# A change to a kernel

A Trainium2 kernel in raw Bass. Each change is traced through the code before it is run; then its result is given, and at the end why.

## The inputs

From the reference program:

~~~python
kernel_name = 'mk_gnn_ffn_d2_gnn_r8_2711c7'
~~~

The reference program's inputs, by name, type and shape:

~~~text
x: float32 [12500, 256]
src: int32 [212500]
dst: int32 [212500]
L0_gnn_W: float32 [256, 256]
L0_gnn_att_src: float32 [4, 64]
L0_gnn_att_dst: float32 [4, 64]
L0_gnn_bias: float32 [256]
L0_ffn_Wr: float32 [256, 8]
L0_ffn_br: float32 [8]
L0_ffn_W1: float32 [8, 256, 256]
L0_ffn_b1: float32 [8, 256]
L0_ffn_g1: float32 [8, 256]
L0_ffn_be1: float32 [8, 256]
L0_ffn_m1: float32 [8, 256]
L0_ffn_v1: float32 [8, 256]
L0_ffn_W2: float32 [8, 256, 256]
L0_ffn_b2: float32 [8, 256]
L0_ffn_g2: float32 [8, 256]
L0_ffn_be2: float32 [8, 256]
L0_ffn_m2: float32 [8, 256]
L0_ffn_v2: float32 [8, 256]
L0_ffn_Wo: float32 [8, 256, 256]
L0_ffn_bo: float32 [8, 256]
L1_gnn_W: float32 [256, 256]
L1_gnn_att_src: float32 [8, 32]
L1_gnn_att_dst: float32 [8, 32]
L1_gnn_bias: float32 [256]
L1_gnn_gamma: float32 [256]
L1_gnn_beta: float32 [256]
L1_ffn_W_gat: float32 [256, 16]
L1_ffn_att_src: float32 [4, 4]
L1_ffn_att_dst: float32 [4, 4]
L1_ffn_b_gat: float32 [16]
L1_ffn_ln_gamma: float32 [16]
L1_ffn_ln_beta: float32 [16]
L1_ffn_W1: float32 [4, 256, 512]
L1_ffn_b1: float32 [4, 512]
L1_ffn_W2: float32 [4, 512, 256]
L1_ffn_b2: float32 [4, 256]
L1_ffn_edge_index: int32 [2, 131072]
~~~

## The kernel

This version passes the check below. Parts that the changes do not touch are left out, as marked.

~~~python
from contextlib import ExitStack
import concourse.bass as bass
from concourse import mybir
ALU = mybir.AluOpType
ACT = mybir.ActivationFunctionType
AX = mybir.AxisListType
F32 = mybir.dt.float32
I32 = mybir.dt.int32
P = 128
NODES, DIM = 12500, 256
NB = -(-NODES // P)
CHUNK = 4
# ... lines 13 to 17 left out
NODE_BITS = 14
NODE_MASK = (1 << NODE_BITS) - 1
KEY = 1 << 29
END = (1 << 30) - (1 << 15)
# ... lines 22 to 26 left out
HALF = 8
BODY = 2 * HALF
LOT = 4
SPAN = 32
class Ctx:
    def __init__(self, nc, stage):
        self.nc, self.stage, self.stack, self.sems = nc, stage, ExitStack(), []
    def __enter__(self):
        self.stack.__enter__()
        return self
    def __exit__(self, *e):
        if e[0] is None and self.sems:
            self.nc.all_engine_barrier()
            self.nc.clear_and_free_semaphores(self.sems)
            self.nc.all_engine_barrier()
        return self.stack.__exit__(*e)
    def sb(self, name, shape, dt=F32):
        return self.stack.enter_context(self.nc.sbuf_tensor(f"{self.stage}_{name}", list(shape), dt))
    def ps(self, name, shape, dt=F32):
        return self.stack.enter_context(self.nc.psum_tensor(f"{self.stage}_{name}", list(shape), dt))
    def sem(self, name):
        self.sems.append(self.nc.alloc_semaphore(f"{self.stage}_{name}"))
        return self.sems[-1]
def loop(eng, start, stop):
    return eng.bass.Fori(start, stop, engines=(eng.engine,), hint_back_edge=True)
class Link:
    def __init__(self, eng, sem, base=0):
        self.eng, self.sem, self.base, self.n = eng, sem, base, 0
    def on(self, eng):
        self.eng = eng
        return self
    def __call__(self, ins):
        self.n += 1
        ins.then_inc(self.sem, 1)
        self.eng.wait_ge(self.sem, self.base + self.n)
def make_constants(nc, c):
    K = {
        "ident": c.sb("ident", [P, P]), "ones": c.sb("ones", [P, P]),
        "iota": c.sb("iota", [P, P]), "iotai": c.sb("iotai", [P, P], I32),
        "low": c.sb("low", [P, 1]), "eps": c.sb("eps", [P, 1]), "bneps": c.sb("bneps", [P, 1]),
    }
    filled, shaped = c.sem("filled"), c.sem("shaped")
    with nc.Block() as block:
        @block.gpsimd
        def _(pool):
            nc.gpsimd.memset(K["ident"][:, :], 0.0).then_inc(filled, 1)
            nc.gpsimd.memset(K["ones"][:, :], 1.0).then_inc(filled, 1)
            nc.gpsimd.memset(K["low"][:, :], LOW)
            nc.gpsimd.memset(K["eps"][:, :], LN_EPS)
            nc.gpsimd.memset(K["bneps"][:, :], BN_EPS)
            nc.gpsimd.iota(K["iotai"][:, :], [[1, P]], base=0, channel_multiplier=0).then_inc(shaped, 1)
            pool.wait_ge(filled, 2)
            nc.gpsimd.affine_select(out=K["ident"][:, :], in_=K["ident"][:, :], compare_op=ALU.not_equal, fill=1.0,
                                    base=0, pattern=[[-1, P]], channel_multiplier=1).then_inc(shaped, 1)
        @block.vector
        def _(dve):
            dve.wait_ge(shaped, 2)
            nc.vector.tensor_copy(K["iota"][:, :], K["iotai"][:, :])
    return K
def sort_keys(nc, K, name, src, dst, keys, tag, own, tables):
    M = keys[0].shape[1]
    LB, PB = M.bit_length() - 1, P.bit_length() - 1
    E = src.shape[0]
    full = E // P
    rest = E - full * P
    edges = full + (rest > 0)
    owned = NB if own else 0
    assert M == 1 << LB and edges + owned <= M and M % 512 == 0 and PB == 7
    shift = NODE_BITS + (1 if own else 0)
    live = lambda block: -(-(edges + owned) // block) * block
    Q = M // 512
    local = LB * (LB + 1) // 2
    ahead = lambda j: local + sum(i + LB for i in range(1, j))
    with Ctx(nc, name) as c:
        srci, dsti = c.sb("srci", [P, edges], I32), c.sb("dsti", [P, edges], I32)
        node, head = c.sb("node", [P, NB], I32), c.sb("head", [P, NB], I32)
        rowno, sign = c.sb("rowno", [P, 1], I32), c.sb("sign", [P, 1])
        across = [c.ps(f"across{q}", [P, 4, P]) for q in range(Q)]
        tables.place(c)
        assert tables.SLOTS == PB and tables.LOT == 8
# ... lines 107 to 112 stand in the diff
                return v[:, :, 0:1, :], v[:, :, 1:2, :]
            v = t.rearrange("c h (x i l) -> c (h x) i l", i=4, l=1 << (j - 1))
            return v[:, :, 0:4:3, :], v[:, :, 1:3, :]
        columns = lambda t, q: t[:, 512 * q:512 * q + 512].rearrange("c (h p) -> c h p", p=P)
        with nc.Block() as block:
            @block.sync
            def _(sp):
                for ap, t in ((src, srci), (dst, dsti)):
                    sp.dma_start(t[:, 0:full], ap[0:full * P].rearrange("(p c) -> p c", p=P)).then_inc(loaded, 16)
                    if rest:
                        sp.dma_start(t[0:rest, full:full + 1],
                                     ap[full * P:E].rearrange("(p c) -> p c", c=1)).then_inc(loaded, 16)
                tables.load(sp)
            @block.gpsimd
# ... lines 127 to 132 stand in the diff
                tt, ts = nc.vector.tensor_tensor, nc.vector.tensor_scalar
                link = Link(dve, made)
                now, n = 0, 0
                def exchange(view):
                    nonlocal now, n
                    if n:
                        dve.wait_ge(stepped, 2 * n)
                    low, high = view(keys[now])
                    to_low, to_high = view(keys[1 - now])
                    tt(to_low, low, high, ALU.min).then_inc(stepped, 1)
                    tt(to_high, low, high, ALU.max).then_inc(stepped, 1)
                    now, n = 1 - now, n + 1
                def mirrored(width, block):
                    def view(t):
                        v = t[:, 0:width].rearrange("p (b s) -> p b s", s=block)
                        return v[:, :, 0:block // 2], v[:, :, block // 2:block][:, :, ::-1]
                    return view
                def apart(width, step):
                    def view(t):
# ... lines 152 to 160 stand in the diff
                if own:
                    link(ts(head[:, :], node[:, :], shift, KEY, ALU.logical_shift_left, ALU.bitwise_or))
                    link(tt(bits(keys[0])[:, edges:edges + NB], head[:, :], node[:, :], ALU.bitwise_or))
                dve.wait_ge(loaded, 64 if rest else 32)
                for a, b, r in ((0, full, P), (full, edges, rest)):
                    if a < b:
                        link(ts(dsti[0:r, a:b], dsti[0:r, a:b], shift, tag, ALU.logical_shift_left, ALU.bitwise_or))
                        link(tt(bits(keys[0])[0:r, a:b], dsti[0:r, a:b], srci[0:r, a:b], ALU.bitwise_or))
                for t in keys:
                    link(ts(t[:, :], t[:, :], sign[:, 0:1], None, ALU.mult))
                for l in range(1, LB + 1):
                    width = min(M, live(max(256, 1 << l)))
                    exchange(mirrored(width, 1 << l))
                    for k in range(l - 2, -1, -1):
                        exchange(apart(width, 1 << k))
                    if l == LB - 2:
                        tables.count(dve, 0, 0)
                        tables.count(dve, 0, 1)
                tables.scale(dve, 0)
                own_moves = 0
                for j in range(1, PB + 1):
                    if j < PB:
                        tables.count(dve, j, 0)
                    for q in range(Q):
                        dve.wait_ge(turned, (j - 1) * 2 * Q + q + 1)
                        (keep, turn), (o_keep, o_turn) = flips(j, across[q][:, :, :]), flips(
                            j, columns(keys[1 - now], q))
                        nc.vector.tensor_copy(o_keep, keep).then_inc(moved, 1)
                        ts(o_turn, turn, -1.0, None, ALU.mult).then_inc(moved, 1)
                        own_moves += 2
                    now = 1 - now
                    dve.wait_ge(moved, own_moves)
                    for k in range(j - 1, -1, -1):
                        exchange(apart(M, 1 << k))
                    if j < PB:
                        tables.count(dve, j, 1)
                    for q in range(Q):
                        dve.wait_ge(turned, (j - 1) * 2 * Q + Q + q + 1)
                        nc.vector.tensor_copy(columns(keys[1 - now], q), across[q][:, :, :]).then_inc(moved, 1)
                        own_moves += 1
                    now = 1 - now
                    dve.wait_ge(moved, own_moves)
                    for k in range(LB - 1, -1, -1):
                        exchange(apart(M, 1 << k))
                        if k == LB // 2 and j < PB:
                            tables.scale(dve, j)
                dve.wait_ge(stepped, 2 * n)
                assert now == settled(M) and n == ahead(PB + 1)
            @block.scalar
            def _(act):
                tables.even(act)
            @block.tensor
            def _(pe):
                for j in range(1, PB + 1):
                    for there, at in ((0, place_of(LB, j)), (j, (place_of(LB, j) + 1 + j) % 2)):
                        pe.wait_ge(stepped, 2 * (ahead(j) + there))
                        for q in range(Q):
                            for h in range(4):
                                mm = nc.tensor.transpose(across[q][:, h, :],
                                                         keys[at][:, (4 * q + h) * P:(4 * q + h + 1) * P],
                                                         K["ident"][:, :])
                            mm.then_inc(turned, 1)
                    tables.multiply(pe, j - 1)
def place_of(LB, j):
    return (LB * (LB + 1) // 2 + sum(i + LB + 2 for i in range(1, j))) % 2
def settled(M):
    return place_of(M.bit_length() - 1, P.bit_length())
class FirstTables:
    SLOTS, LOT, STORES = 7, 8, 4
    def __init__(self, nc, K, name, xin, ws, table, ready):
        self.nc, self.K, self.name, self.ws, self.ready = nc, K, name, ws, ready
        self.xv, self.tv = (t.rearrange("(b p) d -> p b d", p=P) for t in (xin, table))
        self.N = table.shape[0] // P // 2
        self.pairs = [range(s * self.LOT, min(s * self.LOT + self.LOT, self.N)) for s in range(self.SLOTS)]
        assert self.pairs[-1].stop == self.N and len(self.pairs[-1]) > 0
        self.done = [p.stop for p in self.pairs]
    def place(self, c):
        L, C = self.LOT, self.ws.shape[2]
        self.x = [c.sb(f"x{s}", [P, 2, DIM]) for s in range(2 * L)]
        self.xn = [c.sb(f"xn{s}", [P, 2, DIM]) for s in range(L)]
        self.xT = [c.sb(f"xT{h}", [P, KC, 2, P]) for h in range(2)]
        self.rows = [c.sb(f"rows{s}", [P, 2, C]) for s in range(self.STORES)]
        self.stats = c.sb("stats", [P, 2 * L, 6])
        self.mv, self.sd, self.rstd, self.off = ([c.sb(f"{n}{h}", [P, 2 * L, w]) for h in range(2)]
                                                 for n, w in (("mv", 2), ("sd", 1), ("rstd", 1), ("off", 1)))
        self.xTp = [c.ps(f"xTp{h}", [P, KC, 2, P]) for h in range(2)]
        self.hp = [c.ps(f"hp{j}", [P, 512]) for j in range(2)]
        self.x_in = [c.sem(f"x_in{s}") for s in range(2 * L)]
        self.stored = [c.sem(f"stored{s}") for s in range(self.STORES)]
        (self.counted, self.var_ready, self.sd_ready, self.inverted, self.scaled, self.xn_ready, self.xT_ready,
         self.xT_copied, self.h_ready, self.h_copied) = (c.sem(n) for n in (
             "counted", "var_ready", "sd_ready", "inverted", "scaled", "xn_ready", "xT_ready", "xT_copied", "h_ready",
             "h_copied"))
# ... lines 254 to 361 left out
class RouterOrder:
    SLOTS, LOCAL, SEP, PIECES = 6, 4, 32, 7
    def __init__(self, nc, K, c, name, src, dst, sorted_keys, seps, firsts, start, count):
# ... lines 365 to 367 left out
        E = src.shape[0]
        M = self.M = E // P
        self.LB, self.PB = M.bit_length() - 1, P.bit_length() - 1
        assert E == P * M and M == 1 << self.LB and M == 2 * CHUNK * P and self.PB == 7
        SEP = self.SEP
        assert M == SEP * SEP and NB % self.PIECES == 0 and NB % 2 == 0
        self.chunks = self.LOCAL + 2 * self.PB
        words = c.sb(f"{name}words", [P, 4 * M])
        self.srci, self.dsti = (words[:, q * M:(q + 1) * M].bitcast(I32) for q in range(2))
        self.keys = [words[:, q * M:(q + 1) * M] for q in (3, 2)]
        self.rowno, self.sign = c.sb(f"{name}rowno", [P, 1], I32), c.sb(f"{name}sign", [P, 1])
# ... lines 379 to 386 left out
        (self.loaded, self.numbered, self.made, self.stepped, self.turn_ready, self.turned, self.moved, self.emptied,
         self.settled, self.kept, self.firsts_in, self.row_ready, self.seps_in, self.word_ready, self.words_in,
         self.ended, self.start_in) = (c.sem(name + n) for n in (
             "loaded", "numbered", "made", "stepped", "turn_ready", "turned", "moved", "emptied", "settled", "kept",
# ... lines 391 to 394 left out
    def keep(self, sp):
        sp.wait_ge(self.settled, 1)
        sp.dma_start(self.sorted_keys[0:1].rearrange("(p c) -> p c", p=1), self.lead[:, :]).then_inc(self.kept, 16)
        sp.dma_start(self.sorted_keys[1:1 + P * self.M].rearrange("(p c) -> p c", p=P),
                     self.keys[0][:, :].bitcast(I32)).then_inc(self.kept, 16)
        sp.dma_start(self.seps, self.sepc[:, :]).then_inc(self.kept, 16)
        with self.nc.allow_non_contiguous_dma("one word of each partition"):
            sp.dma_start(self.firsts.rearrange("(p c) -> p c", p=P), self.keys[0][:, 0:1]).then_inc(self.kept, 16)
# ... lines 403 to 408 left out
    def number(self):
        nc = self.nc
        nc.gpsimd.iota(self.rowno[:, :], [[0, 1]], base=0, channel_multiplier=1).then_inc(self.numbered, 1)
        nc.gpsimd.iota(self.target[:, :], [[P, NB]], base=1, channel_multiplier=1).then_inc(self.numbered, 1)
# ... lines 413 to 427 left out
    def turn(self, pe, banks, count):
        pe.wait_ge(self.turn_ready, count)
        for q, bank in enumerate(banks):
            for h in range(4):
                mm = self.nc.tensor.transpose(bank[:, h, :], self.keys[0][:, (4 * q + h) * P:(4 * q + h + 1) * P],
                                              self.K["ident"][:, :])
            mm.then_inc(self.turned, 1)
    def vector(self, dve, banks):
        nc, K, keys, M = self.nc, self.K, self.keys, self.M
        tt, ts = nc.vector.tensor_tensor, nc.vector.tensor_scalar
        link = Link(dve, self.made)
        stepped, moved, turned = self.stepped, self.moved, self.turned
        bits = lambda t: t[:, :].bitcast(I32)
# ... lines 441 to 461 left out
        nc.vector.memset(self.lead[:, :], END).then_inc(self.made, 1)
        nc.vector.memset(self.start[0:1, 0:1], 0.0).then_inc(self.made, 1)
        link.n = 2
        dve.wait_ge(self.made, 2)
        dve.wait_ge(self.numbered, 2)
        link(ts(self.target[:, :], self.target[:, :], NODE_BITS, KEY, ALU.logical_shift_left, ALU.bitwise_or))
        link(ts(self.rowno[:, :], self.rowno[:, :], 1, None, ALU.bitwise_and))
        link(nc.vector.tensor_copy(self.sign[:, :], self.rowno[:, :]))
        link(ts(self.sign[:, :], self.sign[:, :], -2.0, 1.0, ALU.mult, ALU.add))
        dve.wait_ge(self.loaded, 32)
        link(ts(self.dsti[:, :], self.dsti[:, :], NODE_BITS, KEY, ALU.logical_shift_left, ALU.bitwise_or))
        link(tt(bits(keys[1]), self.dsti[:, :], self.srci[:, :], ALU.bitwise_or))
        link(ts(keys[1][:, :], keys[1][:, :], self.sign[:, 0:1], None, ALU.mult))
        yield
        spent = 1
        for l in range(1, self.LB + 1):
            for k in range(l - 1, -1, -1):
                if k == l - 1:
                    exchange(*mirrored(keys[now], 1 << l), *mirrored(keys[1 - now], 1 << l))
                else:
                    exchange(*apart(keys[now], 1 << k), *apart(keys[1 - now], 1 << k))
# ... lines 483 to 485 left out
        assert now == 0
# ... lines 487 to 491 left out
        assert spent == self.SLOTS * self.LOCAL
        for j in range(1, self.PB + 1):
            now = j % 2
            for q, bank in enumerate(banks):
                dve.wait_ge(turned, turns + q + 1)
                (keep, turn), (o_keep, o_turn) = flips(j, bank[:, :, :]), flips(j, columns(keys[now], q))
# ... lines 498 to 501 left out
            for slot in range(1, 5):
                for k in range(j - max(2 * slot - 3, 0) - 1, max(j - 2 * slot, -1), -1):
                    exchange(*apart(keys[now], 1 << k), *apart(keys[1 - now], 1 << k))
                if slot == 4:
                    assert now == 0
# ... lines 507 to 509 left out
            for q, bank in enumerate(banks):
                dve.wait_ge(turned, turns + q + 1)
                nc.vector.tensor_copy(columns(keys[now], q), bank[:, :, :]).then_inc(moved, 1)
# ... lines 513 to 516 left out
            for k in range(self.LB - 1, -1, -1):
                exchange(*apart(keys[now], 1 << k), *apart(keys[1 - now], 1 << k))
                if k % 2 == 0 and k:
                    yield
            assert now == 0
# ... lines 522 to 524 left out
            else:
                link(nc.vector.tensor_copy(self.sepc[:, :], keys[0][:, ::self.SEP]))
# ... lines 527 to 536 left out
        assert self.PIECES < 2 * self.SLOTS
# ... lines 538 to 577 left out
class EdgeSums:
    G, LAG = 42, 1
    def __init__(self, nc, K, c, cols, H, F, table, sorted_keys, start, count, nodes, made, fill, rsum, endi, has):
# ... lines 581 to 587 left out
        assert self.REST > 0 and self.NG % 2 == 0
# ... lines 589 to 593 left out
        self.ad = c.sb("read", [P, most, H])
# ... lines 595 to 597 left out
        self.head0, self.base = c.sb("rehead0", [P, 1], I32), c.sb("rebase", [P, 1], I32)
# ... lines 599 to 601 left out
        (self.loaded, self.numbered, self.moved, self.ready, self.began_in, self.ad_in, self.piece, self.diff_ready,
         self.exp_ready, self.piece_done, self.kept) = (c.sem("re" + n) for n in (
             "loaded", "numbered", "moved", "ready", "began_in", "ad_in", "piece", "diff_ready", "exp_ready",
# ... lines 605 to 609 left out
        assert cols - -(-2 * (cols + 1) // X) >= 2 * self.G
# ... lines 611 to 619 left out
    def split_keys(self, dve):
        nc, cols, has, first, tmpn = self.nc, self.cols, self.has, self.first, self.tmpn
        dst, dstf, inner, before = self.dst, self.dstf, self.lone, self.run
        link = Link(dve, self.ready)
        ts, tt, copy = nc.vector.tensor_scalar, nc.vector.tensor_tensor, nc.vector.tensor_copy
# ... lines 625 to 627 left out
        link(ts(self.src[:, :], dst[:, 1:cols + 1], NODE_MASK, None, ALU.bitwise_and))
        link(ts(dst[:, :], dst[:, :], NODE_BITS, NODE_MASK, ALU.arith_shift_right, ALU.bitwise_and))
# ... lines 630 to 636 left out
        dve.wait_ge(self.numbered, 1)
        link(copy(self.goal[:, :], self.base[:, :]))
# ... lines 639 to 645 left out
        link(nc.vector.scalar_tensor_tensor(out=tmpn[:, :], in0=self.start[:, :], scalar=-1.0,
                                            in1=self.count[:, :], op0=ALU.add, op1=ALU.add))
        link(ts(tmpn[:, :], tmpn[:, :], 0.0, None, ALU.max))
        link(copy(self.endi[:, :], tmpn[:, :]))
        assert link.n == self.SPLIT
    def span(self, g):
        return (g * self.G, self.G if g < self.NG else self.REST)
    def fetch(self, pool):
        nc, G = self.nc, self.G
        nc.gpsimd.iota(self.base[:, :], [[0, 1]], base=0, channel_multiplier=self.cols).then_inc(self.numbered, 1)
# ... lines 656 to 679 left out
    def highs(self, dve, g, col, n, landed):
        nc, H, W, X = self.nc, self.H, self.W, self.X
        tt, ts, scan = nc.vector.tensor_tensor, nc.vector.tensor_scalar, nc.vector.tensor_tensor_scan
        link = Link(dve, self.piece, g * (self.HIGHS + self.SUMS))
# ... lines 684 to 696 left out
        link(nc.vector.scalar_tensor_tensor(out=score, in0=score, scalar=SLOPE, in1=score, op0=ALU.mult, op1=ALU.max))
# ... lines 698 to 707 left out
        assert link.n == self.HIGHS
    def sums(self, dve, g, col, n):
        nc, H, W, D = self.nc, self.H, self.W, self.D
        link = Link(dve, self.piece, g * (self.HIGHS + self.SUMS) + self.HIGHS)
# ... lines 712 to 724 left out
        assert link.n == self.SUMS
# ... lines 726 to 814 left out
def edge_layout(nc, K, name, keys, cols, sorted_keys, lay):
    M = keys.shape[1]
# ... lines 817 to 819 left out
    with Ctx(nc, name) as c:
        lead = c.sb("lead", [1, 1], I32)
        spread, below = c.sb("spread", [P, P]), c.sb("below", [P, M])
# ... lines 823 to 825 left out
        rows = c.sb("rows", [P, M])
# ... lines 827 to 842 left out
        (numbered, spread_ready, spread_turned, kept, row_ready, row_in, pos_ready, win_in, masks_ready, ready, turned,
         taken, stored, ch) = (c.sem(n) for n in (
             "numbered", "spread_ready", "spread_turned", "kept", "row_ready", "row_in", "pos_ready", "win_in",
# ... lines 846 to 851 left out
        with nc.Block() as block:
            @block.sync
            def _(sp):
                sp.dma_start(sorted_keys[1:1 + P * M].rearrange("(p c) -> p c", p=P), keys[:, :].bitcast(I32))\
# ... lines 856 to 869 left out
            def _(pool):
                nc.gpsimd.iota(blockno[:, :], [[0, 1]], base=0, channel_multiplier=1).then_inc(numbered, 1)
                nc.gpsimd.iota(tilei[:, :], [[1, KB]], base=0, channel_multiplier=KB).then_inc(numbered, 1)
# ... lines 873 to 882 left out
            def _(dve):
                link = Link(dve, ch)
                tt, ts, stt = nc.vector.tensor_tensor, nc.vector.tensor_scalar, nc.vector.scalar_tensor_tensor
                link(nc.vector.memset(lead[:, :], END))
                link(nc.vector.tensor_copy(spread[:, :], keys[:, 0:1].to_broadcast([P, P])))
                dve.sem_inc(spread_ready, 1)
                dve.wait_ge(numbered, 2)
# ... lines 890 to 895 left out
                link(ts(at[:, :], row[:, :], float(M), None, ALU.mult))
# ... lines 897 to 931 left out
                link(ts(dsti[:, :, :], win[:, :, :], NODE_BITS + 1, NODE_MASK, ALU.arith_shift_right, ALU.bitwise_and))
                link(nc.vector.tensor_copy(dstf[:, :, :], dsti[:, :, :]))
                link(ts(win[:, :, :], win[:, :, :], NODE_MASK, None, ALU.bitwise_and))
# ... lines 935 to 961 left out
def sum_messages(nc, K, name, tiles, H, table, lay, acc, arena, beside):
    W, R, D, G, T = DIM + H, DIM + 2 * H, DIM // H, H // 4, SPAN
    N = tiles // T
    LOTS, LEAD, BANKS, RING = T // LOT, 4, 4, 4
    HEAD = T // 2
    STEPS = 19
    WC, AC = slice(DIM, DIM + H), slice(DIM, DIM + 2 * H)
    assert tiles % T == 0 and N % 2 == 0 and H % 4 == 0 and T % BANKS == 0 and LOTS % RING == 0
    with Ctx(nc, name) as c:
# ... lines 971 to 977 left out
        to = [c.sb(f"to{q}", [P, LOT, P]) for q in range(RING)]
# ... lines 979 to 996 left out
        with nc.Block() as block:
# ... lines 998 to 1048 left out
            def _(act):
                def rows_to(a, k, q, turn):
# ... lines 1051 to 1053 left out
                    for u in range(LOT):
                        ab = nc.scalar.activation(to[s][:, u, :], K["iota"][:, :], ACT.Abs,
# ... lines 1056 to 1094 left out
            def _(pe):
# ... lines 1096 to 1123 left out
                def early(a, k):
                    for u in range(HEAD):
# ... lines 1126 to 1128 left out
                def both(b, a, k):
                    turn_in(k)
                    for u in range(HEAD, T):
                        if u == HEAD + 15:
# ... lines 1133 to 1142 left out
                for u in range(HEAD, T):
                    add_up(1, N - 1, u)
            @block.vector
            def _(dve):
# ... lines 1147 to 1234 left out
                            op0=ALU.add, op1=ALU.add).then_inc(weighed, 1)
                    elif s == 12:
                        done(14)
                        stt(out=wide(score[:, :, :, :]), in0=wide(score[:, :, :, :]), scalar=SLOPE,
                            in1=wide(score[:, :, :, :]), op0=ALU.mult, op1=ALU.max).then_inc(weighed, 1)
                        stt(out=fixc[:, :], in0=fixc[:, :], scalar=SLOPE, in1=fixc[:, :], op0=ALU.mult, op1=ALU.max)\
                            .then_inc(weighed, 1)
                    elif s == 13:
                        done(16)
                        tt(low[:, :, :], score[:, 0, :, :], score[:, 1, :, :], ALU.subtract).then_inc(weighed, 1)
                        tt(fixc[:, :], fixc[:, :], score[:, 1, :, 0], ALU.subtract).then_inc(weighed, 1)
                    elif s == 14:
                        done(18)
                        ts(fixc[:, :], fixc[:, :], FLOOR, None, ALU.max).then_inc(weighed, 1)
                    elif s == 17:
                        dve.wait_ge(fix_exp, k + 1)
                        ts(fix[0:1, :], fix[0:1, :], -1.0, None, ALU.add).then_inc(fix_ready, 1)
                def blocks(a, u, n):
                    _, b = nc.values_load_multi_w_load_instructions(
                        blk[a][0:1, u:u + n], engines=[mybir.EngineType.DVE], min_val=0, max_val=NB - 1)
                    return b
                def message(a, k, u):
                    if u == 0:
                        dve.wait_ge(exp_ready, k + 1)
                    m = slot[a][:, u, 0:DIM].rearrange("p (h d) -> p h d", h=H)
                    tt(m, m, slot[a][:, u, WC].unsqueeze(2).to_broadcast([P, H, D]), ALU.mult).then_inc(msg_ready, 1)
                def add(k, u, b):
                    row = acc[:, bass.ds(b, 1), :].rearrange("p a c -> p (a c)")
                    dve.wait_ge(added, k * T + u + BANKS)
                    if u == 0:
                        dve.wait_ge(fixed, k + 1)
                        part = row[:, 0:DIM].rearrange("p (h d) -> p h d", h=H)
                        stt(out=part, in0=fixp[:, 0:H].unsqueeze(2).to_broadcast([P, H, D]), scalar=1.0, in1=part,
                            op0=ALU.add, op1=ALU.mult)
                        stt(out=row[:, WC], in0=fixp[:, 0:H], scalar=1.0, in1=row[:, WC],
                            op0=ALU.add, op1=ALU.mult).then_inc(corrected, 1)
                        dve.wait_ge(corrected, k + 1)
                    dve.wait_ge(summed, k * T + u + 1 + RING * LOT)
                    tt(row, row, sump[u % BANKS][:, 0:W], ALU.add).then_inc(added, 1)
                def early(a, k):
                    for u in range(HEAD):
                        message(a, k, u)
                        if u == 1:
                            weigh(17, a, k, None)
                        if u == LEAD:
                            b = blocks(a, 0, 2 * LOT)
                        elif u == LEAD + 2 * LOT:
                            b = blocks(a, 2 * LOT, LOT)
                        if u >= LEAD:
                            add(k, u - LEAD, b[(u - LEAD) % (2 * LOT)])
                def both(o, a, k, turn):
                    b = blocks(o, HEAD - LEAD, 2 * LOT)
                    for s in range(HEAD):
                        weigh(s, a, k, turn)
                        message(o, k - 1, HEAD + s)
                        if s == 2 * LOT:
                            b = blocks(o, HEAD - LEAD + 2 * LOT, 2 * LOT)
                        add(k - 1, HEAD - LEAD + s, b[s % (2 * LOT)])
                    b = blocks(o, T - LEAD, LOT)
                    for u in range(LEAD):
                        message(a, k, u)
                        if u == 1:
                            weigh(17, a, k, None)
                        add(k - 1, T - LEAD + u, b[u])
                    b = blocks(a, 0, 2 * LOT)
                    for u in range(LEAD, HEAD):
                        message(a, k, u)
                        if u == LEAD + 2 * LOT:
                            b = blocks(a, 2 * LOT, LOT)
                        add(k, u - LEAD, b[(u - LEAD) % (2 * LOT)])
                nc.vector.memset(acc[:, :, :], 0.0).then_inc(added, BANKS)
                nc.vector.memset(passb[:, :, T:T + 1], LOW).then_inc(cleared, 1)
                nc.vector.memset(over[:, 0, :, T:T + 1], LOW).then_inc(cleared, 1)
                nc.vector.memset(over[:, 1, :, T:T + 1], 0.0).then_inc(cleared, 1)
                dve.wait_ge(cleared, 3)
                for s in range(HEAD):
                    weigh(s, 0, 0, 0)
                early(0, 0)
                with loop(dve, 0, N // 2 - 1) as i:
                    both(0, 1, i * 2 + 1, i)
# ... lines 1315 to 1324 stand in the diff
    copied = c.sem("x_copied")
    zero = arena[:, 0:extra * DIM // 100]
    take = extra * DIM // 100
    blank = fill.rearrange("(p c) w -> p (c w)", p=P)
    part = blank.shape[1] // 8
    assert part <= take
    with Ctx(nc, "begin") as s:
        loaded, cleared, ch = s.sem("loaded"), s.sem("cleared"), s.sem("ch")
        work = []
        for w, att_src, att_dst, ws, at in layers:
            F = w.shape[1]
            att, prod = arena[:, take:take + 2 * F], arena[:, take + 2 * F:take + (2 + KC) * F]
            work.append((w, att_src, att_dst, ws, at, F, att.rearrange("p (q f) -> p q f", q=2),
                         prod.rearrange("p (k f) -> p k f", k=KC)))
            take += (2 + KC) * F
        with nc.Block() as block:
            @block.sync
            def _(sp):
                for w, att_src, att_dst, ws, at, F, att, prod in work:
                    sp.dma_start(ws[:, :, at:at + F], w.rearrange("(k p) f -> p k f", p=P)).then_inc(loaded, 16)
                    for q, a in enumerate((att_src, att_dst)):
                        sp.dma_start(att[:, q, :], a.rearrange("h d -> (h d)").partition_broadcast(P))\
                          .then_inc(loaded, 16)
                sp.dma_start(xp[0:NODES, :].rearrange("(a b) d -> a (b d)", a=100),
                             x.rearrange("(a b) d -> a (b d)", a=100)).then_inc(copied, 16)
                sp.wait_ge(cleared, 1)
                sp.dma_start(xp[NODES:ROWS, :].rearrange("(a b) d -> a (b d)", a=100), zero[0:100, :])\
                  .then_inc(copied, 16)
                for q in range(8):
                    sp.dma_start(blank[:, q * part:(q + 1) * part], zero[:, 0:part]).then_inc(copied, 16)
            @block.vector
            def _(dve):
                link = Link(dve, ch)
                nc.vector.memset(zero, 0.0).then_inc(cleared, 1)
                dve.wait_ge(loaded, 16 * 3 * len(work))
                for w, att_src, att_dst, ws, at, F, att, prod in work:
                    H = att_src.shape[0]
                    for q, o in ((0, 0 if at else F), (1, at + F if at else F + H)):
                        link(nc.vector.tensor_tensor(prod, ws[:, :, at:at + F],
                                                     att[:, q, :].unsqueeze(1).to_broadcast([P, KC, F]), ALU.mult))
                        link(nc.vector.tensor_reduce(ws[:, :, o:o + H], prod.rearrange("p k (h d) -> p k h d", h=H),
                                                     AX.X, ALU.add))
    return copied, 160
def node_tables(nc, K, name, xin, ws, table, keep):
    N, XS, HS = NB // 2, 4, 4
    assert NB % 2 == 0
    C, TW = ws.shape[2], table.shape[1]
    with Ctx(nc, name) as c:
        x = [c.sb(f"x{s}", [P, 2, DIM]) for s in range(XS)]
        xn = [c.sb(f"xn{h}", [P, 2, DIM]) for h in range(2)]
        xT = [c.sb(f"xT{h}", [P, KC, 2, P]) for h in range(2)]
        rows = [c.sb(f"rows{s}", [P, 2, C]) for s in range(HS)] if keep is None else []
        stats = [c.sb(f"stats{h}", [P, 2, 6]) for h in range(2)]
        mv = [c.sb(f"mv{h}", [P, 2, 2]) for h in range(2)]
        sd = [c.sb(f"sd{h}", [P, 2, 1]) for h in range(2)]
        rstd = [c.sb(f"rstd{h}", [P, 2, 1]) for h in range(2)]
        xTp = [c.ps(f"xTp{h}", [P, KC, 2, P]) for h in range(2)]
        hp = [[c.ps(f"hp{h}{j}", [P, 512]) for j in range(2)] for h in range(2)]
        (var_ready, sd_ready, scaled, xn_ready, xT_ready, xT_copied, h_ready, h_copied, counted) = (
            c.sem(n) for n in ("var_ready", "sd_ready", "scaled", "xn_ready", "xT_ready", "xT_copied", "h_ready",
                               "h_copied", "counted"))
        x_in = [c.sem(f"x_in{s}") for s in range(XS)]
        stored = [c.sem(f"stored{s}") for s in range(HS)]
        xv = xin.rearrange("(b p) d -> p b d", p=P)
        tv = table.rearrange("(b p) d -> p b d", p=P)
        made = lambda n: rows[n % HS][:, :, :] if keep is None else keep[:, 2 * n:2 * n + 2, :]
        with nc.Block() as block:
            @block.sync
            def _(sp):
                for n in range(N):
                    if n >= XS:
                        sp.wait_ge(xn_ready, n - XS + 1)
                    sp.dma_start(x[n % XS][:, :, :], xv[:, 2 * n:2 * n + 2, :]).then_inc(x_in[n % XS], 16)
            @block.vector
            def _(dve):
                def spread(n):
                    h = n % 2
                    if n >= 2:
                        dve.wait_ge(xn_ready, n - 1)
                    dve.wait_ge(x_in[n % XS], 16 * (n // XS + 1))
# ... lines 1405 to 1485 left out
def finish_and_route(nc, K, name, acc, H, xin, xout, bias, gamma, ws, table, keep, arena, beside, start, count, fill):
    D = DIM // H
    N, R = NB // 2, 4
    C, TW = ws.shape[2], table.shape[1]
    assert NB % 2 == 0 and TW == C
    with Ctx(nc, name) as c:
# ... lines 1492 to 1517 left out
        blocks = lambda d: d.rearrange("(b p) d -> p b d", p=P)
        xv, ov, tv = blocks(xin), blocks(xout), blocks(table)
# ... lines 1520 to 1721 left out
def mix_experts(nc, K, name, acc, H, bias, xin, xout, beta, lifted, w, order, spare):
# ... lines 1723 to 1729 left out
    with Ctx(nc, name) as c:
# ... lines 1731 to 1755 left out
        with nc.Block() as block:
# ... lines 1757 to 1774 left out
            def _(pool):
# ... lines 1776 to 1795 left out
                assert order.chunks + 6 == NCH - 1
# ... lines 1797 to 1911 left out
            def _(dve):
# ... lines 1913 to 1923 left out
                base = link.n
                part = lambda i, J: acc[:, bass.ds(i * CHUNK, J), 0:DIM]
                def normal(i, J=CHUNK):
# ... lines 1927 to 1939 left out
                    assert link.n == XLINKS
                def step(i, J, later, looped=False):
                    link = Link(dve, ch, i * LINKS + base)
# ... lines 1943 to 1980 left out
                    assert link.n == LINKS
                assert NE == order.SLOTS + 2
# ... lines 1983 to 1993 left out
                assert next(ordering, True)
# ... lines 1995 to 2015 left out
def expert_outputs(nc, K, name, xin, z, w, edges, room):
# ... lines 2017 to 2025 left out
    with Ctx(nc, name) as c:
# ... lines 2027 to 2040 left out
        with nc.Block() as block:
# ... lines 2042 to 2145 left out
            def _(dve):
# ... lines 2147 to 2150 left out
                def normal(i, J=CHUNK):
# ... lines 2152 to 2156 left out
                    assert link.n == LINKS
# ... lines 2158 to 2175 left out
                assert NE == 4
# ... lines 2177 to 2185 left out
def choose_and_sum(nc, K, name, rsum, endi, has, H, NE, asn, adn, hn, bias, gamma, beta, xin, z, out):
    F, X = H * NE, 2 * H + H * NE
    PARTS = ((0, 16), (16, 44), (44, NB))
    N, XS, YS = NB // 2, 8, 4
    REST = NODES - (NB - 1) * P
    assert NB % 2 == 0 and REST > 0 and all(a % 2 == 0 for a, _ in PARTS)
# ... lines 2192 to 2325 left out
                def add(n):
                    s = n % XS
                    dve.wait_ge(x_in[s], 32 * (n // XS + 1))
                    if n >= YS:
                        dve.wait_ge(stored[n % YS], 16 * (n // YS))
                    if n:
                        dve.wait_ge(done, n)
                    for e in range(NE):
                        for j in range(2):
                            before = x[s] if e == 0 else ysum
                            o = y[n % YS] if e == NE - 1 else ysum
                            m = stt(out=o[:, j, :], in0=zs[s][:, j, e * DIM:(e + 1) * DIM],
                                    scalar=gate[:, 2 * n + j, e:e + 1], in1=before[:, j, :], op0=ALU.mult, op1=ALU.add)
                        if e < NE - 1:
                            m.then_inc(summed, 1)
                            dve.wait_ge(summed, n * (NE - 1) + e + 1)
                    m.then_inc(done, 1)
# ... lines 2343 to 2347 left out
def gnn_two_layers(nc, a, out):
    def dram(name, shape, dt=F32):
        return nc.dram_tensor(name, shape, dt).ap()
    with Ctx(nc, "k") as c:
# ... lines 2352 to 2376 left out
        assert RE == P * rcols
        rsorted = dram("rsorted", (1 + RE,), I32)
        rstart, rcount = c.sb("rstart", [P, NB]), c.sb("rcount", [P, NB])
        E = a["src"].shape[0]
# ... lines 2381 to 2385 left out
        assert P * cols + 2 <= P * slots + P
# ... lines 2387 to 2390 left out
        with Ctx(nc, "so") as s:
            keys = [s.sb(f"keys{j}", [P, slots]) for j in range(2)]
            sort_keys(nc, K, "sk", a["src"], a["dst"], keys, KEY | 1 << NODE_BITS, True,
                      FirstTables(nc, K, "g0nt", xs[0], wide[0], htab[0], ready))
            edge_layout(nc, K, "el", keys[settled(slots)], cols, sorted_keys, lay)
# ... lines 2396 to 2448 left out
~~~

## The check

Each version is built for the chip and then run in the instruction-level simulator with its race detector on. The run must end, and the outputs must be finite and agree with the reference within bounds. A version can fail by a data race, a semaphore race, a deadlock, NaN or inf, wrong values, a read of memory that it has not written, or a refusal by the build. The simulator fills memory that was never written with NaN and refuses most reads of bytes that still belong to an earlier tile.

## Change 1, to the kernel above

~~~diff
--- before.py
+++ after.py
@@ -107,6 +107,8 @@
         loaded, numbered, made, stepped, turned, moved = (
             c.sem(n) for n in ("loaded", "numbered", "made", "stepped", "turned", "moved"))
         bits = lambda t: t[:, :].bitcast(I32)
+        apiece = (NB * P - (M - full)) // P
+        assert apiece > 0 and NB * P <= NODE_MASK
         def flips(j, t):
             if j == PB:
                 v = t.rearrange("c h (i l) -> c h i l", i=2)
@@ -127,6 +129,9 @@
             def _(pool):
                 nc.gpsimd.iota(rowno[:, :], [[0, 1]], base=0, channel_multiplier=1).then_inc(numbered, 1)
                 nc.gpsimd.iota(node[:, :], [[1, NB]], base=0, channel_multiplier=NB).then_inc(numbered, 1)
+                for t in keys:
+                    nc.gpsimd.iota(bits(t)[:, full:M], [[1, M - full]], base=END, channel_multiplier=apiece)\
+                      .then_inc(numbered, 1)
                 tables.store(pool)
             @block.vector
             def _(dve):
@@ -152,9 +157,7 @@
                         v = t[:, 0:width].rearrange("p (b i s) -> p b i s", i=2, s=step)
                         return v[:, :, 0, :], v[:, :, 1, :]
                     return view
-                for t in keys:
-                    link(nc.vector.memset(bits(t), END))
-                dve.wait_ge(numbered, 2)
+                dve.wait_ge(numbered, 4)
                 link(ts(rowno[:, :], rowno[:, :], 1, None, ALU.bitwise_and))
                 link(nc.vector.tensor_copy(sign[:, :], rowno[:, :]))
                 link(ts(sign[:, :], sign[:, :], -2.0, 1.0, ALU.mult, ALU.add))
@@ -1315,10 +1318,12 @@
                     both(1, 0, i * 2 + 2, i + 1)
                 both(0, 1, N - 1, N // 2 - 1)
                 for u in range(HEAD, T):
+                    if (u - HEAD) % LOT == 0:
+                        b = blocks(1, u - LEAD, LOT)
                     message(1, N - 1, u)
-                for u in range(HEAD - LEAD, T):
-                    if (u - HEAD + LEAD) % LOT == 0:
-                        b = blocks(1, u, LOT)
+                    add(N - 1, u - LEAD, b[u % LOT])
+                b = blocks(1, T - LEAD, LOT)
+                for u in range(T - LEAD, T):
                     add(N - 1, u, b[u % LOT])
 def begin(nc, c, x, xp, arena, fill, layers):
     extra = ROWS - NODES
~~~

### Trace

1. Hunks in the diff's order.
   - Hunk 1, `sort_keys`: adds `apiece = (NB * P - (M - full)) // P` and an assert. It touches no memory.
   - Hunk 2, the gpsimd block: two `iota` instructions write `bits(t)[:, full:M]` for both tensors of `keys`, and each increments `numbered`.
   - Hunk 3, the vector block: removes `link(nc.vector.memset(bits(t), END))` for both key tensors. The wait on `numbered` goes from 2 to 4, and `made` loses two counts.
   - Hunk 4, the tail of `sum_messages`: the last sixteen `message` calls are interleaved with `add` calls, and `blocks` loads are split into lots of four. It touches `slot[1]`, `acc`, `sump`, `blk[1]`, `msg_ready`, `added` and `summed`.

2. Hunk 1 numbers. `NB` is 98, so `NB * P` is 12544, below `NODE_MASK` of 16383. Take an illustration: M = 2048 and full = 1562. Then M − full = 486 and apiece = 12058 // 128 = 94. The largest offset is 127·94 + 485 = 12423, below 12544. In general 127·apiece + (M − full) − 1 stays below `NB * P`, because 128·apiece + (M − full) ≤ 12544. `END` is 2^30 − 2^15, so END plus an offset stays below 2^30 and its low 14 bits name a row below 12544. Bit 14 remains 0 and the bits above remain as in `END`.

3. What does the layout stage do with such keys? It computes `ts(dsti, win, NODE_BITS + 1, NODE_MASK, arith_shift_right, bitwise_and)`. END >> 15 is 32767, and masking gives 16383, as for the old padding. `ts(win, win, NODE_MASK, None, bitwise_and)` used to give 0 and now gives row numbers up to about 12423. These lie inside the padded 12544 rows. Whether iota forms integers near 2^30 exactly, the Trainium skill does not say. Rounded values would only repeat some padding or shift it within a few dozen, so no verdict is drawn from that.

4. Ordering of hunks 2 and 3. Four gpsimd instructions each add 1 to `numbered`: rowno, node, keys[0] and keys[1]. `dve.wait_ge(numbered, 4)` needs all four completions, so no subset can satisfy it. The DVE touches keys only after this wait, so the iota writes are ordered before the integer ORs into keys[0]. The removed memsets carried two `link` waits on `made`. `Link` counts from its own `n`, so the next link increments to 1 and waits for 1. No printed line waits on `made` from elsewhere in this stage. No semaphore fault appears.

5. Which bytes did the removed memset cover that the iotas do not? The old line `memset(bits(t), END)` wrote all M columns of both tensors. The iotas write only columns full..M−1. Columns 0..full−1 need another writer.
   - keys[0]: `for a, b, r in ((0, full, P), (full, edges, rest))` first does `tt(bits(keys[0])[0:r, a:b], dsti, srci, bitwise_or)` with r = 128. Columns 0..full−1 are written on all 128 partitions. Column full is written on `rest` rows, with its other rows holding iota values. With `own`, columns edges..edges+97 hold owned keys. Every byte of keys[0] has a writer.
   - keys[1]: no line between the wait and the sign multiply names it. The owned keys and the edge keys go only to `keys[0]`. Columns 0..full−1 have no writer.

6. Is keys[1][:, 0:full] read before a write? The unchanged lines are
   `for t in keys:`
   `link(ts(t[:, :], t[:, :], sign[:, 0:1], None, ALU.mult))`.
   First trip: t = keys[0], fully written. Second trip: t = keys[1], and the instruction's input is all M columns. With the illustrative sizes that is 1562 of 2048 columns per partition with no earlier write. The first `exchange`, which writes `keys[1 - now]` = keys[1], comes after this loop, so it cannot supply the bytes.

7. Could another instruction have written those bytes under this name? `keys` is allocated in `gnn_two_layers` as `s.sb(f"keys{j}", [P, slots])` just before `sort_keys`. `FirstTables.place` allocates its own x, xn, xT, rows and statistics buffers; its methods are left out, but its constructor is not given `keys`. The sync block loads only `srci` and `dsti` before `tables.load`. If the addresses had served an older tensor, reading them would be a read of another tile's leftovers, also refused.

8. Would the garbage reach the result? The first merge steps run with now = 0: they read keys[0] and write `view(keys[1])` over `width` columns, before keys[1] is read as a source. The width never shrinks as l rises: `min(M, live(max(256, 1 << l)))`, with `live` rounding edges + owned up to a block. Padding beyond that width is iota-filled in both tensors. So the NaN in keys[1] would be overwritten and the sort would probably come out right. The multiply itself still reads unwritten memory, and this alone breaks the check. NaN in its output is a consequence of that read.

9. Hunk 4, first trip: u = 16, (16 − 16) % 4 = 0, `blocks(1, 12, 4)`, then `message(1, N-1, 16)` and `add(N-1, 12, b[0])`. 16 % 4 and 12 % 4 are both 0, so the index is right. Middle trip: u = 24 loads blocks 20..23, and add 20 uses b[0]. Last trip: u = 31 uses b[3] from blocks 24..27 for add 27. Then `blocks(1, 28, 4)` serves adds 28..31 with b[0..3]. Adds 12..31 each occur once.

10. Can the interleaving hang? `add` for u = 12 waits on `added` at k·32 + 16, which the memset's increment of 4 plus the earlier adds provide. Its `summed` wait concerns message 12, issued long before. The same four-message lead is used in `both`: `message(o, k - 1, HEAD + s)`, then `add(k - 1, HEAD - LEAD + s, ...)`. The PE's `add_up` body is left out, so its exact waits are not settled. The DVE side asks for nothing later than a message already issued, and the shift is towards fewer queued messages per PSUM bank.

11. Weighing. Hunk 4, the padding values and the `numbered` count show no printed fault. The read of keys[1][:, 0:full] by the sign multiply is certain on every schedule and comes early in the kernel, before any sort step. The forecast is a failure by a read of never-written memory. A report phrased as NaN on the way is the nearest alternative, since the simulator fills such memory with NaN.

Verdict before the run: it reads memory that it has not written, or goes out of bounds (chance of passing: 5 in 100).

### Result

The version read memory that it had not written, or went out of bounds.

~~~text
RuntimeError: Attempt to read data for sbuf tensor so_keys1 (id: 24) accessed memory that's partially uninitialized
~~~

## Trying a fix

Steps 5 and 6 found it: `so_keys1` is `keys[1]`, and the read is the second trip of the sign multiply, over columns 0 to `full` that no iota writes. The repair keeps the narrower fill and limits that trip to `full:M`; the first exchange supplies the rest.

~~~diff
--- before.py
+++ after.py
@@ -170,6 +170,6 @@
                         link(ts(dsti[0:r, a:b], dsti[0:r, a:b], shift, tag, ALU.logical_shift_left, ALU.bitwise_or))
                         link(tt(bits(keys[0])[0:r, a:b], dsti[0:r, a:b], srci[0:r, a:b], ALU.bitwise_or))
-                for t in keys:
-                    link(ts(t[:, :], t[:, :], sign[:, 0:1], None, ALU.mult))
+                for t in (keys[0][:, :], keys[1][:, full:M]):
+                    link(ts(t, t, sign[:, 0:1], None, ALU.mult))
                 for l in range(1, LB + 1):
                     width = min(M, live(max(256, 1 << l)))
~~~

Both multiplies now read only written columns. The first `exchange` writes `keys[1]` over a width that covers `edges + owned`, before `keys[1]` becomes a source. Link counts are unchanged. On odd partitions the negated padding descends, so padding beyond the first width may be misordered among itself, but never against real keys. Iota values near 2^30 and left-out layout lines remain the risk; a pass is likely. Chance of passing: 87 in 100.

The patched version passed the check.

The run confirms that the refused read is gone with the column iotas and the tail loop kept; the patched version was not run on a chip. The patch cures the fault, adds no wait and gives up no part of the change. In the cause, "columns 0 to `full`" ends at `full` - 1, since the iotas write column `full`. The run tested all hunks together, so it proves neither the padding nor the tail loop alone.

## Why change 1 failed

The deciding rule comes from the check: a VectorE instruction's read of SBUF that was never written is refused, whatever later becomes of the value. Before the change, `link(nc.vector.memset(bits(t), END))` wrote every column of both tensors and so protected the same multiply.

By the printed code the unwritten products would be overwritten before any use, so on a chip (not run) the garbage would not reach the result; only the checker objects.

The trace in hindsight. The forecast was right. Step 5 decided it by asking which bytes the removed memset covered that the iotas do not, and step 6 found the reader. Both hold. The sizes in step 2 were an illustration. Step 1 errs on a side point: the tail's `blocks` loads were already in lots of four, and hunk 4 only moves them among the `message` calls.

Step 3 left open whether `iota` is exact near 2^30, and step 10 rested on the left-out `add_up`. The failing run settled neither. The patched version keeps both the iotas and the tail loop and passed in the simulator, which shows that together they do no harm there, not that `iota` is exact.

To carry over. When a whole-buffer fill is narrowed, list for each buffer who writes the remaining bytes before every instruction that still reads any of them.
